# A change to a kernel

A Trainium2 kernel in Tile for eight cores. Each change is traced through the code before it is run; then its result is given, and at the end why.

## The inputs

From the reference program:

~~~python
kernel_name = 'mk_adaln_d1_jaxref_r8_442876'
~~~

The reference program's inputs, by name, type and shape, before any split over the cores:

~~~text
L0_attn_X: bfloat16 [4, 1024, 128]
L0_attn_Wq: bfloat16 [128, 128]
L0_attn_bq: bfloat16 [128]
L0_attn_Wk: bfloat16 [128, 128]
L0_attn_bk: bfloat16 [128]
L0_attn_Wv: bfloat16 [128, 128]
L0_attn_bv: bfloat16 [128]
L0_attn_Wo: bfloat16 [128, 128]
L0_attn_bo: bfloat16 [128]
L0_ffn_Wqkv: bfloat16 [6, 128, 3072]
L0_ffn_q_scale: bfloat16 [6, 64]
L0_ffn_k_scale: bfloat16 [6, 64]
L0_ffn_Wo: bfloat16 [6, 1024, 128]
L0_ffn_ln_g: bfloat16 [6, 128]
L0_ffn_ln_b: bfloat16 [6, 128]
L0_ffn_W1: bfloat16 [6, 128, 682]
L0_ffn_b1: bfloat16 [6, 682]
L0_ffn_W2: bfloat16 [6, 341, 128]
L0_ffn_b2: bfloat16 [6, 128]
L0_c: bfloat16 [4, 128]
L0_wmod: bfloat16 [128, 768]
~~~

## The kernel

This version passes the check below. Parts that the changes do not touch are left out, as marked.

~~~python
import numpy as np
import ml_dtypes
import concourse.bass as bass
from concourse import mybir
AF = mybir.ActivationFunctionType
ALU = mybir.AluOpType
bf = mybir.dt.bfloat16
f32 = mybir.dt.float32
T = 512
H = 34
W = H + T
NEG = -1e30
# ... lines 13 to 16 left out
def _tables():
# ... lines 18 to 22 left out
    sc = base[:, None] ** ((t[None, :] - 239.0) / 16.0)
    tabs = np.stack([np.cos(ang) * sc, np.sin(ang) * sc, np.cos(ang) / sc, np.sin(ang) / sc])
# ... lines 25 to 31 left out
    mask_h = np.tile(m, (1, 2))
# ... lines 33 to 42 left out
    cst = np.concatenate(
        [
            np.eye(128), mask, mask_h, sel, np.full((128, 128), 1.0 / 128), np.eye(128) - 1.0 / 128, np.roll(mask, 32, axis=0), selb,
# ... lines 46 to 58 left out
def kernel(tc, ins, outs):
    nc = tc.nc
    V, A, G, PE = nc.vector, nc.scalar, nc.gpsimd, nc.tensor
# ... lines 62 to 76 left out
    ):
# ... lines 78 to 112 left out
        ident = cst[:, 0:128]
        mask = cst[:, 128:224]
        mask_h = cst[:, 224:290]
# ... lines 116 to 139 left out
        flag = kp.tile([128, 1], f32, name="flag")
        gq.dma_start(out=flag[:], in_=flag_d[bass.ds(pid, 1), :].rearrange("o p -> p o"))
# ... lines 142 to 146 left out
        def load_wqk(l):
# ... lines 148 to 150 left out
            for w in range(2):
                G.tensor_copy(
# ... lines 153 to 166 left out
        for nm, src in (("qs", "L0_ffn_q_scale"), ("ks", "L0_ffn_k_scale")):
            for ab in range(2):
                dst = put(f"{nm}{ab}", 6)
                for g in range(4):
                    sp.dma_start(out=dst[:, 32 * g : 32 * g + 32], in_=ins[src][:, 32 * ab : 32 * ab + 32])
# ... lines 172 to 184 left out
        def token_norm(m):
            ks = slice(4 * m, 4 * m + 4)
# ... lines 187 to 191 left out
            A.activation(rs[:, ks], rs[:, ks], AF.Exp, scale=-0.5)
# ... lines 193 to 195 left out
        def load_vec():
            ps = smallt("ps_vec1", (128, 128), bf)
            PE.transpose(ps[:], R2[:], ident)
# ... lines 199 to 204 left out
        def modulation(mp, c_col, wmod_, mod_):
            e_ = mp.tile([128, 1], f32, name="e_")
            A.activation(e_[:], c_col, AF.Exp, scale=-1.0)
            V.tensor_scalar(e_[:], e_[:], 1.0, None, op0=ALU.add)
# ... lines 209 to 219 left out
            V.tensor_reduce(mod_[:], ps[:], op=ALU.add, axis=mybir.AxisListType.X)
            V.tensor_scalar(mod_[:, 1:5:3], mod_[:, 1:5:3], 1.0, None, op0=ALU.add)
            g_ = mod_[:, 2:6:3]
            sg = mp.tile([128, 2], f32, name="sg")
            ab_ = mp.tile([128, 2], f32, name="ab")
            V.tensor_scalar(sg[:], g_, 0.0, 2.0, op0=ALU.is_ge, op1=ALU.mult)
            V.tensor_scalar(sg[:], sg[:], -1.0, None, op0=ALU.add)
# ... lines 227 to 235 left out
        PE.transpose(ps[:], R[:], ident)
# ... lines 237 to 242 left out
        with tc.sbuf_pool(name="att", bufs=1) as ap, tc.sbuf_pool(name="attp", bufs=4) as app:
            hT = ap.tile([128, 1024], bf, name="hT")
            def hidden(m):
                ps = smallt("ps_hT", (128, 4, 128), bf)
                for k in range(4):
                    PE.transpose(ps[:, k, :], xn[:, 4 * m + k, :], ident)
                V.tensor_scalar(
                    hT[:, 512 * m : 512 * m + 512].rearrange("d (p t) -> d t p", t=4), ps[:], ca1, sa, op0=ALU.mult, op1=ALU.add
# ... lines 251 to 254 left out
            for i in (1, 0, 2):
                PE.transpose(ps[:, i, :], wat[:, i, :], ident)
# ... lines 257 to 266 left out
            G.memset(VA[:], 0.0)
            G.memset(wopad[:], 0.0)
            G.tensor_copy(wopad[:, :, :, 0:8], wat[:, 3, :].rearrange("d (u g e) -> d u g e", u=4, g=4))
# ... lines 270 to 272 left out
            def proj_k(u, m):
# ... lines 274 to 277 left out
                else:
                    V.tensor_scalar(KT[:, u, 512 * m : 512 * m + 512], ps[:], vcol("bk", u), None, op0=ALU.add)
            def proj_q(u):
                ps = smallt("ps_q")
                PE.matmul(ps[:], wpad[:, 0, u].rearrange("d g e -> d (g e)"), hT[:, 0:512], start=True, stop=True)
                V.tensor_scalar(QT[:, u, :], ps[:], vcol("bq", u), None, op0=ALU.add)
# ... lines 284 to 290 left out
            def busy(ps, n, cols=512):
                for _ in range(n):
                    PE.matmul(ps, ident, cst[:, 0:cols], start=True, stop=True, skip_group_check=True)
            def scores(h, u, kp_):
                sc = [bigt("sca"), bigt("scb")]
                for kk in range(2):
                    kb = 2 * kp_ + kk
                    for g in range(4):
                        r0 = slice(32 * g, 32 * g + 8)
                        PE.matmul(
                            sc[g // 2][:, g % 2, 256 * kk : 256 * kk + 256],
                            KT[r0, u, 128 * kb : 128 * kb + 128], QT[r0, u, 256 * h : 256 * h + 256],
                            start=True, stop=True, tile_position=(32 * g, 0), skip_group_check=True,
                        )
                for i in range(2):
                    p_ = app.tile([128, 2, 512], bf, name="pm", bufs=6)
                    A.activation(p_[:], sc[i][:], AF.Exp, scale=1.0 / float(np.sqrt(8.0)))
                    pm[h, u, kp_, i] = p_
            def values(h, u, kp_):
                if kp_ == 0:
                    acc[h, u] = smallt("acc", (128, 2, 256))
                for kk in range(2):
                    kb = 2 * kp_ + kk
                    for what in range(2):
                        for g in range(4):
                            PE.matmul(
                                acc[h, u][32 * g : 32 * g + 32, what, :], ones32[:] if what else VA[:, kb, 4 * u + g, :],
                                pm[h, u, kp_, g // 2][:, g % 2, 256 * kk : 256 * kk + 256],
                                start=(kb == 0 and what == 0), stop=(kb == 7), tile_position=(0, 32 * g), skip_group_check=True,
                            )
            def finish(h, u):
                hs = slice(256 * h, 256 * h + 256)
# ... lines 323 to 336 left out
            def out_a(h):
                hs = slice(256 * h, 256 * h + 256)
# ... lines 339 to 341 left out
                V.scalar_tensor_tensor(x1b[:, hs], ps[:], ga, xTb[:, hs], op0=ALU.mult, op1=ALU.add)
                V.scalar_tensor_tensor(X1[:, hs], ps[:], ga, xTb[:, hs], op0=ALU.mult, op1=ALU.add)
            def out_b(h):
                hs = slice(256 * h, 256 * h + 256)
# ... lines 346 to 352 left out
            def out_c(h):
                hs = slice(256 * h, 256 * h + 256)
# ... lines 355 to 357 left out
                A.activation(lv[:, hs], lv[:, hs], AF.Exp, scale=-0.5)
                if h == 1:
                    V.tensor_tensor(tail[:], xc[:, T - H : T], lv[:, T - H : T], op=ALU.mult)
                    V.tensor_scalar(tail[:], tail[:], cb1, sb_, op0=ALU.mult, op1=ALU.add)
                V.tensor_tensor(xc[:, hs], xc[:, hs], lv[:, hs], op=ALU.mult)
                V.tensor_scalar(x[:, hs], xc[:, hs], cb1, sb_, op0=ALU.mult, op1=ALU.add)
# ... lines 364 to 369 left out
            def tables(l):
                TC = TCs[l] = s2.tile([128, 2, 2, W], bf, name="TC")
                TS = TSs[l] = s2.tile([128, 2, 2, W], bf, name="TS")
                for w, nm in ((0, "qs"), (1, "ks")):
                    for ab in range(2):
                        G.tensor_scalar(TC[:, w, ab, :], tabs[:, 2 * w, :], vcol(f"{nm}{ab}", l), 1.0, op0=ALU.mult, op1=ALU.mult)
                    G.tensor_scalar(TS[:, w, 0, :], tabs[:, 2 * w + 1, :], nqs[:, 6 * w + l : 6 * w + l + 1], 1.0, op0=ALU.mult, op1=ALU.mult)
                    G.tensor_scalar(TS[:, w, 1, :], tabs[:, 2 * w + 1, :], vcol(f"{nm}0", l), 1.0, op0=ALU.mult, op1=ALU.mult)
# ... lines 378 to 386 left out
            vh = kp.tile([128, 8, 64], bf, name="VH0")
            flag64 = kp.tile([128, 64], bf, name="flag64")
            hsum_f = kp.tile([128, 32], bf, name="hsum_f")
            with tc.manual_schedule(engines={mybir.EngineType.PE, mybir.EngineType.Activation}):
# ... lines 391 to 395 left out
                scores(*steps[0])
                recs = {}
                for k, (h, u, k_) in enumerate(steps):
                    if k + 1 < 32:
                        scores(*steps[k + 1])
# ... lines 401 to 409 left out
                    if k == 9:
                        ps = smallt("ps_xT", (128, 4, 128), bf)
                        for i in range(4):
                            PE.transpose(ps[:, i, :], Xt[:, i, :], ident)
                        V.tensor_scalar(xTb[:].rearrange("d (p t) -> d t p", t=4), ps[:], gabo[:], None, op0=ALU.add)
                    if k == 19:
                        ps = smallt("ps_wo4", (128, 4, 128), bf)
                        for i in range(4):
                            PE.transpose(ps[:, i, :], wopad[:, i].rearrange("d g e -> d (g e)"), ident)
                        V.tensor_copy(woT[:], ps[:])
                    if k == 11:
# ... lines 421 to 426 left out
                        G.tensor_scalar(hsum_f[:], hsum, flag[:], None, op0=ALU.mult)
                        G.memset(flag64[:], 1.0)
                        G.tensor_scalar(flag64[:], flag64[:], flag[:], None, op0=ALU.mult)
# ... lines 430 to 435 left out
                    if k == 17:
# ... lines 437 to 443 left out
                        for c in range(3):
                            n = min(128, 341 - 128 * c)
                            dst = vcol(f"b1a{c}", 0, 12)[0:n]
                            V.tensor_tensor(dst, dst, ps[0:n, 2 * c : 2 * c + 2, :].rearrange("p a l -> p (a l)"), op=ALU.add)
                        for l in range(6):
                            G.tensor_scalar(w1_all[:, l, :], w1_all[:, l, :], vcol("lng", l), 1.0, op0=ALU.mult, op1=ALU.mult)
# ... lines 450 to 458 left out
        with (
            tc.sbuf_pool(name="wk", bufs=3) as wk,
            tc.sbuf_pool(name="wk1", bufs=1) as w1p,
        ):
            K = w1p.tile([128, 4, 2, T], bf, name="K")
            Q = w1p.tile([128, 4, 2, 32 + T], bf, name="Q")
            KH = w1p.tile([128, 4, 2, H], bf, name="KH")
# ... lines 466 to 471 left out
            def layer(l, x, xs, ev):
                def wview(w, u, ab):
                    return wqk[l][:, w, u, ab].rearrange("d g e -> d (g e)")
                TC, TS = TCs.pop(l), TSs.pop(l)
                slot = ev[:, bass.ds((pid // 2) * 2, 1), :].rearrange("p o f -> p (o f)")
                V.tensor_scalar(xs[64:128, 1 : H + 1], slot[64:128, :], flag[64:128], 1.0, op0=ALU.mult, op1=ALU.mult)
                V.tensor_scalar(xs[0:64, 1:H], slot[0:64, 1:H], flag[0:64], 1.0, op0=ALU.mult, op1=ALU.mult)
                xm = xs[:, H:W]
                sqs = {}
                def dest(u, w):
                    return Q[:, u, :, 32 : 32 + T] if w == 0 else K[:, u, :, :]
                Es = {}
                def unit(u, w):
# ... lines 485 to 488 left out
                    e = Es[u, w] = wk.tile([128, 2, 512], bf, name="E", bufs=6)
                    A.copy(e[:], ps[:])
                def square(u, w):
                    e = Es[u, w]
                    sq = sqs[u, w] = wk.tile([128, 2, 512], bf, name="sq", tag="sq", bufs=4)
                    if u in (1, 3):
                        A.activation(sq[:], e[:], AF.Square)
                    else:
                        (V if u == 0 else G).tensor_tensor(sq[:], e[:], e[:], op=ALU.mult)
                t2p = {}
                def rope_pool(u, w):
                    t2 = t2p[u, w] = wk.tile([128, 2, 512], bf, name="t2p", bufs=2)
                    for ab in range(2):
                        G.tensor_tensor(t2[:, ab, :], Es[u, w][:, 1 - ab, :], TS[:, w, ab, H:W], op=ALU.mult)
                def rope(u, w):
                    e = Es.pop((u, w))
                    t1 = wk.tile([128, 2, 512], bf, name="t1", tag="t1", bufs=2)
                    V.tensor_tensor(t1[:], e[:], TC[:, w, :, H:W], op=ALU.mult)
                    if u in (1, 3):
                        t2 = t2p.pop((u, w))
                    else:
                        t2 = wk.tile([128, 2, 512], bf, name="t2", bufs=2)
                        for ab in range(2):
                            V.tensor_tensor(t2[:, ab, :], e[:, 1 - ab, :], TS[:, w, ab, H:W], op=ALU.mult)
                    V.tensor_tensor(dest(u, w), t1[:], t2[:], op=ALU.add)
                def vproj(j, eng=None):
                    ps = smallt("ps_vj")
                    c0 = 1 if j < 0 else H + 64 * j
                    wv = wv_all[:, l].rearrange("d (a s f) -> d a s f", a=2, s=2)
                    for s in range(2):
# ... lines 519 to 525 stand in the diff
                    ssp = smallt("ssp")
                    for ab in range(2):
                        for w in range(2):
                            for s in range(2):
                                c0 = 32 * (2 * w + s)
                                PE.matmul(
                                    ssp[c0 : c0 + 32, :], sel, sqs[2 * pp + s, w][:, ab, :],
                                    start=(ab == 0), stop=(ab == 1), tile_position=(0, c0), skip_group_check=True,
                                )
                    return ssp
                def norms2(ssp):
                    mx = wk.tile([128, 512], f32, name="mx", bufs=1)
                    V.tensor_scalar(mx[:], ssp[:], 1e-24, None, op0=ALU.max)
                    A.activation(mx[:], mx[:], AF.Ln, scale=float(2.0**32))
                    nn = wk.tile([128, 512], bf, name="nn", bufs=2)
                    A.activation(nn[:], mx[:], AF.Exp, scale=-0.5)
                    return nn
                nbss = {}
                def spread(pp, nn, nbusy):
                    nbt = [bigt("nb0"), bigt("nb1")]
                    busy(nbt[0][:, 0, :], nbusy)
                    for s in range(2):
                        for w in range(2):
                            r0 = slice(64 * w + 32 * s, 64 * w + 32 * s + 32)
                            PE.matmul(nbt[s][:, w, :], selb[r0, :], nn[r0, :], start=True, stop=True, tile_position=(r0.start, 0))
                    for s in range(2):
                        nbs = nbss[pp, s] = wk.tile([128, 2, 512], bf, name="nbs", bufs=3)
                        A.mul(nbs[:], nbt[s][:], float(2.0**16))
                def scale(pp):
                    for s in range(2):
                        u = 2 * pp + s
                        nbs = nbss.pop((pp, s))
                        for w in range(2):
                            d_ = dest(u, w)
                            V.tensor_tensor(d_, d_, nbs[:, w : w + 1, :].to_broadcast([128, 2, 512]), op=ALU.mult)
                EH = wk.tile([128, 2, 4, 2, 33], bf, name="EH", bufs=1)
                def halo_unit():
                    psh = bigt("psh")
                    for w in range(2):
                        for u in range(4):
                            for ab in range(2):
                                PE.matmul(psh[:, w, 33 * (2 * u + ab) : 33 * (2 * u + ab) + 33], wview(w, u, ab), xs[:, 1:H], start=True, stop=True)
                    A.copy(EH[:].rearrange("p w u a f -> p w (u a f)"), psh[:, :, 0:264])
# ... lines 569 to 574 stand in the diff
                        for ab in range(2):
                            for w in range(2):
                                for s in range(2):
                                    c0 = 32 * (2 * w + s)
                                    PE.matmul(
                                        ssh[c0 : c0 + 32, pp, :], sel, sqh[:, w, 2 * pp + s, ab, :],
                                        start=(ab == 0), stop=(ab == 1), tile_position=(0, c0), skip_group_check=True,
                                    )
                    mxh = wk.tile([128, 2, 33], f32, name="mxh", bufs=1)
                    V.tensor_scalar(mxh[:], ssh[:], 1e-24, None, op0=ALU.max)
                    A.activation(mxh[:], mxh[:], AF.Ln, scale=float(2.0**32))
                    nnh = wk.tile([128, 2, 33], bf, name="nnh", bufs=1)
                    A.activation(nnh[:], mxh[:], AF.Exp, scale=-0.5)
                    return nnh
                def halo_scale(nnh):
                    nbh = [bigt("nbh0"), bigt("nbh1")]
                    nbhs = wk.tile([128, 2, 4, 33], bf, name="nbhs", bufs=1)
                    for pp in range(2):
                        for s in range(2):
                            for w in range(2):
                                r0 = slice(64 * w + 32 * s, 64 * w + 32 * s + 32)
# ... lines 596 to 618 stand in the diff
                    for c in range(4):
                        for g in range(4):
                            r0 = slice(32 * g, 32 * g + 32)
                            PE.matmul(
                                sc[g // 2][32 * c : 32 * c + 32, g % 2, 0:384].rearrange("p (j q) -> p j q", j=4), ident[r0, r0],
                                (mask if c % 2 == g % 2 else mask_r)[r0, :].unsqueeze(1).to_broadcast([32, 4, 96]),
                                start=True, stop=False, tile_position=(32 * g, 32 * c), skip_group_check=True,
                            )
                    for jj in range(4):
                        j = 4 * i + jj
                        n = 96 if j < 7 else 64
                        for ab in range(2):
                            for s in range(2):
                                for g in range(4):
                                    r0 = slice(32 * g, 32 * g + 32)
                                    PE.matmul(
                                        sc[g // 2][64 * s : 64 * s + 64, g % 2, 96 * jj : 96 * jj + n],
                                        K[r0, 2 * pp + s, ab, 64 * j : 64 * j + 64],
                                        Q[r0, 2 * pp + s, ab, 32 + 64 * j : 32 + 64 * j + n],
                                        start=False, stop=True, tile_position=(32 * g, 64 * s), skip_group_check=True,
                                    )
                    for gp in range(2):
                        p = wk.tile([128, 2, 4, 96], bf, name="P", bufs=8)
                        A.activation(p[:].rearrange("p i j q -> p i (j q)"), sc[gp][:, :, 0:384], AF.Exp, scale=8.0)
                        P[pp, i, gp] = p
# ... lines 644 to 665 stand in the diff
                    for j in range(8):
                        n = 96 if j < 7 else 64
                        for g in range(4):
                            PE.matmul(
                                dn[32 * g : 32 * g + 32, 64 * j : 64 * j + n], hsum, pblk(pp, g, j)[:, 0:n],
                                start=(j == 0), stop=True, tile_position=(0, 32 * g), skip_group_check=True,
                            )
                def dens_halo(pp):
                    for g in range(4):
                        PE.matmul(
                            dns[pp][32 * g : 32 * g + 32, 0:32], hsum_f[:], PH[:, g, pp, 1:33],
                            start=False, stop=True, tile_position=(0, 32 * g), skip_group_check=True,
                        )
                def dens_inv(pp):
                    ld = wk.tile([128, 512], f32, name="mx", bufs=1)
                    A.activation(ld[:], dns[pp][:], AF.Ln)
                    recd[pp] = wk.tile([128, 512], bf, name="recd", bufs=2)
                    A.activation(recd[pp][:], ld[:], AF.Exp, scale=-1.0)
                def dens_range(pp):
                    dn = dns.pop(pp)
                    V.tensor_reduce(rng_f[:, 0, l, pp : pp + 1], dn[:], op=ALU.max, axis=mybir.AxisListType.X)
                    V.tensor_reduce(rng_f[:, 1, l, pp : pp + 1], dn[:], op=ALU.min, axis=mybir.AxisListType.X)
                def values(pp, gg):
                    pv = pvs[pp, gg] = bigt("pv")
                    for j in range(-1, 8):
                        for e in range(2):
                            g = 2 * gg + e
                            for s in range(2):
                                if j < 0:
                                    continue
                                hs = slice(64 * s, 64 * s + 64)
                                n = 96 if j < 7 else 64
                                PE.matmul(
                                    pv[64 * e : 64 * e + 64, s, 64 * j : 64 * j + n], vt[hs, j, 4 * pp + g, :], pblk(pp, g, j)[hs, 0:n],
                                    start=(j == 0), stop=True, tile_position=(64 * s, 64 * e), skip_group_check=True,
                                )
                def values_halo(pp, gg):
                    for e in range(2):
                        g = 2 * gg + e
                        for s in range(2):
                            hs = slice(64 * s, 64 * s + 33)
                            PE.matmul(
                                pvs[pp, gg][64 * e : 64 * e + 64, s, 0:32], vh[hs, 4 * pp + g, :], PH[hs, g, pp, 1:33],
                                start=False, stop=True, tile_position=(64 * s, 64 * e), skip_group_check=True,
                            )
                nbv = {}
                def inv_spread(pp, gg, hf):
                    nb = nbv[pp, gg, hf] = smallt("nbv", (128, 2, 256))
                    rs_ = slice(64 * gg, 64 * gg + 64)
                    for s in range(2):
                        PE.matmul(
# ... lines 717 to 723 stand in the diff
                    nb = nbv.pop((pp, gg, hf))
                    V.tensor_tensor(attnT[:, 4 * pp + gg : 4 * pp + gg + 3 : 2, hs], pvs[pp, gg][:, :, hs], nb[:], op=ALU.mult)
                x1 = s2.tile([128, T], f32, name="x1", bufs=1)
                xs2 = s2.tile([128, T], bf, name="xs2", bufs=1)
                def query_m1():
                    nh = bigt("nh")
                    for k2 in (0, 4):
                        for pp in range(2):
                            for g in range(4):
                                for s in range(2):
                                    h0 = 64 * s
                                    col = 2 * pp + g // 2
                                    q0 = 64 * (g % 2)
                                    p1 = PH[h0 : h0 + 33, g, pp, 0:1]
                                    lt = vh[h0 : h0 + 33, 4 * pp + g, :] if k2 == 0 else flag64[h0 : h0 + 33, :]
                                    PE.matmul(nh[q0 : q0 + 64, s, k2 + col : k2 + col + 1], lt, p1, start=True, stop=True, tile_position=(h0, q0), skip_group_check=True)
                    rh = wk.tile([128, 2, 4], f32, name="rh", bufs=1)
                    V.tensor_scalar(rh[:], nh[:, :, 4:8], 1e-30, None, op0=ALU.max)
                    V.reciprocal(rh[:], rh[:])
                    aTh = wk.tile([128, 4, 2], bf, name="aTh", bufs=1)
                    V.tensor_tensor(aTh[:].rearrange("p c s -> p s c"), nh[:, :, 0:4], rh[:], op=ALU.mult)
                    return aTh
                def wo_m1(aTh):
                    ps = smallt("ps_wh", (128, 1))
                    for c in range(8):
                        pp, s, gg = c // 4, (c // 2) % 2, c % 2
                        PE.matmul(ps[:], wo_all[:, l, c, :], aTh[:, 2 * pp + gg, s : s + 1], start=(c == 0), stop=(c == 7))
                    V.tensor_tensor(xs2[64:128, 0:1], ps[64:128, :], xs[64:128, H : H + 1], op=ALU.add)
                def wo_first():
# ... lines 753 to 755 left out
                    V.tensor_tensor(x1[:], ps[:], x[:], op=ALU.add)
                def wo_half(hf):
                    c0, c1 = 256 * hf, 256 * hf + 256
# ... lines 759 to 761 left out
                    V.tensor_tensor(x1[:, c0:c1], ps[:], x1[:, c0:c1], op=ALU.add)
# ... lines 763 to 767 left out
                hn = wk.tile([128, T], bf, name="hn", tag="hn", bufs=1)
                lnsq = wk.tile([128, T], bf, name="lnsq", tag="lnsq", bufs=1)
                lnv = wk.tile([128, T], f32, name="lnv", tag="lnv", bufs=1)
                def ln(hf):
                    hs = slice(256 * hf, 256 * hf + 256)
# ... lines 773 to 779 left out
                    A.activation(lnv[:, hs], lnv[:, hs], AF.Exp, scale=-0.5)
                    V.tensor_tensor(hn[:, hs], ps[:], lnv[:, hs], op=ALU.mult)
                def ff_up(hn):
                    us, pss = [], []
                    for c in range(3):
# ... lines 785 to 790 left out
                        gl = wk.tile([128, T], bf, name="gl", bufs=3)
                        A.activation(gl[0:n, :], ps[0:n, 1, :], AF.Gelu, bias=vcol(f"b1g{c}", l)[0:n])
                        uu = wk.tile([128, T], bf, name="uu", bufs=3)
                        V.scalar_tensor_tensor(uu[0:n, :], ps[0:n, 0, :], vcol(f"b1a{c}", l)[0:n], gl[0:n, :], op0=ALU.add, op1=ALU.mult)
                        us.append((uu, n))
                    return us
                def ff_down(us):
# ... lines 798 to 802 left out
                    def put(dst, a, b):
                        V.scalar_tensor_tensor(dst, ps[:, a:b], b2, x1[:, a:b], op0=ALU.add, op1=ALU.add)
# ... lines 805 to 818 left out
                with tc.manual_schedule(engines={E_.PE, E_.Activation, E_.DVE}):
# ... lines 820 to 826 left out
                    rope_pool(1, 1)
                    rope(0, 0)
                    square(1, 0)
                    unit(2, 0)
                    square(1, 1)
                    unit(2, 1)
                    rope(0, 1)
                    ss0 = norms(0)
                    square(2, 0)
                    square(2, 1)
                    sqh = halo_unit()
                    nn0 = norms2(ss0)
                    rope(1, 0)
                    unit(3, 0)
                    rope_pool(3, 0)
                    vproj(1)
                    spread(0, nn0, 2)
                    rope(1, 1)
                    vproj(2, V)
                    unit(3, 1)
# ... lines 847 to 852 stand in the diff
                    rope(2, 0)
                    ss1 = norms(1)
                    nn1 = norms2(ss1)
                    scores(0, 1, 0)
                    rope(2, 1)
                    rope(3, 0)
                    spread(1, nn1, 0)
                    nnh = halo_norm(sqh)
                    rope(3, 1)
                    warm(0)
# ... lines 863 to 890 stand in the diff
                    dens_range(1)
                    values(1, 0)
                    values_halo(1, 0)
# ... lines 894 to 905 stand in the diff
                    ln(0)
                    ln(1)
                    if l < 3:
                        load_wqk(l + 3)
                    A.preload_act_table_set("gelu_and_others")
                    us = ff_up(hn)
                    if l < 5:
                        A.preload_act_table_set(LN_SET)
                    nxt = ff_down(us)
                if l < 5:
                    tables(l + 1)
                return xnew, xsn, nxt
            for l in range(6):
                x, xs, ev = layer(l, x, xs, ev)
            fin = wk.tile([128, 514], bf, name="fin", tag="sq", bufs=4)
            lo_, hi_ = float(2.0**-96), float(2.0**96)
            lof, hif = float(2.0**-60), float(2.0**60)
            ok = wk.tile([128, 256], f32, name="ok", tag="t1", bufs=2)
            V.memset(ok[:], 1.0)
            V.tensor_scalar(ok[:, 0:12], rng_f[:, 0], hif, None, op0=ALU.is_le)
# ... lines 926 to 935 left out
            V.tensor_scalar(okr[:], okr[:], -1.0, 1.0, op0=ALU.mult, op1=ALU.add)
            V.tensor_tensor(fin[:, 512:514], okr[:], okr[:], op=ALU.max)
            y = wk.tile([128, T], bf, name="y", tag="sq", bufs=4)
            V.scalar_tensor_tensor(y[:], x[:], gb, X1[:], op0=ALU.mult, op1=ALU.add)
            ps = smallt("ps_y", (128, 4, 128), bf)
            yv = y[:].rearrange("d (p t) -> d t p", t=4)
            for k in range(4):
                PE.transpose(ps[:, k, :], yv[:, k, :], ident)
# ... lines 944 to 959 left out
        def ln_cols(pool, src, n, out_f32):
# ... lines 961 to 971 left out
            A.activation(r_[:], r_[:], AF.Exp, scale=-0.5)
            V.tensor_tensor(out_f32, out_f32, r_[:], op=ALU.mult)
        def softmax_rows(pool, s_, n, scale, h, width):
            m_ = pool.tile([128, 1], f32, name="m_")
            V.tensor_reduce(m_[:], s_, op=ALU.max, axis=mybir.AxisListType.XY if n > 1 else mybir.AxisListType.X)
            V.tensor_scalar(m_[:], m_[:], -scale, None, op0=ALU.mult)
            p_ = pool.tile([128, width], bf, name="p_")
            A.activation(p_[:].rearrange("q (n k) -> q n k", n=n) if n > 1 else p_[:], s_, AF.Exp, bias=m_[:], scale=scale)
            return p_
        def again():
            with tc.sbuf_pool(name="again", bufs=1) as r1, tc.sbuf_pool(name="again2", bufs=2) as r2:
# ... lines 983 to 993 left out
                for i in range(4):
                    PE.transpose(ps[:, i, :], wat_[:, i, :], ident)
# ... lines 996 to 1040 left out
                with tc.For_i(0, 4, 1) as b:
# ... lines 1042 to 1045 left out
                    for k in range(8):
                        ps = smallt("ps_xt", (128, 128), bf)
                        PE.transpose(ps[:], Xt_[:, k, :], ident)
                        V.tensor_copy(xT[:, 128 * k : 128 * k + 128], ps[:])
                    for m in range(2):
                        cs = slice(512 * m, 512 * m + 512)
                        xh = r2.tile([128, 512], f32, name="xh")
                        ln_cols(r2, xT[:, cs], 512, xh[:])
                        V.tensor_scalar(hT_[:, cs], xh[:], mod_[:, 1:2], mod_[:, 0:1], op0=ALU.mult, op1=ALU.add)
                    for m in range(2):
                        cs = slice(512 * m, 512 * m + 512)
                        for u in range(4):
                            for i, (dst, bias) in enumerate(((QT_, "bq"), (KT_, "bk"))):
                                ps = smallt("ps_qk")
                                PE.matmul(ps[:], wpad_[:, i, u].rearrange("d g e -> d (g e)"), hT_[:, cs], start=True, stop=True)
                                V.tensor_scalar(dst[:, u, cs], ps[:], vcol(bias, u), None, op0=ALU.add)
# ... lines 1062 to 1066 left out
                    with tc.For_i(0, 8, 1) as t:
                        qb = r2.tile([128, 4, 128], bf, name="qb")
                        V.tensor_copy(qb[:], QT_[:, :, bass.ds(t * 128, 128)])
                        for u in range(4):
                            for g in range(4):
                                r0 = slice(32 * g, 32 * g + 8)
                                s_ = bigt("s_")
                                for m in range(2):
                                    PE.matmul(
                                        s_[:, m, :], qb[r0, u, :], KT_[r0, u, 512 * m : 512 * m + 512],
                                        start=True, stop=True, tile_position=(32 * g, 0),
# ... lines 1078 to 1080 left out
                                for k in range(8):
                                    PE.transpose(pt[:, k, :], p_[:, 128 * k : 128 * k + 128], ident)
# ... lines 1083 to 1091 left out
                        PE.transpose(ps[:], oa[:].rearrange("p h e -> p (h e)"), ident)
# ... lines 1093 to 1096 left out
                        V.tensor_scalar(o_[:], ps[:], vcol("bo"), mod_[:, 2:3], op0=ALU.add, op1=ALU.mult)
                        xq = r2.tile([128, 128], f32, name="xq")
                        V.tensor_copy(xq[:], xT[:, bass.ds(t * 128, 128)])
                        V.tensor_tensor(o_[:], o_[:], xq[:], op=ALU.add)
                        V.tensor_copy(X1s[:, bass.ds(t * 128, 128)], o_[:])
                    for m in range(2):
                        cs = slice(512 * m, 512 * m + 512)
                        xh = r2.tile([128, 512], f32, name="xh")
                        ln_cols(r2, X1s[:, cs], 512, xh[:])
                        V.tensor_scalar(
                            xcur[:, 33 + 512 * m : 545 + 512 * m], xh[:], mod_[:, 4:5], mod_[:, 3:4], op0=ALU.mult, op1=ALU.add
                        )
                    with tc.For_i(0, 6, 1) as l:
# ... lines 1110 to 1134 left out
                        with tc.For_i(0, 8, 1) as t:
# ... lines 1136 to 1142 left out
                            for u in range(4):
                                for w in range(2):
# ... lines 1145 to 1156 left out
                                    A.activation(n_[:], n_[:], AF.Ln, scale=float(2.0**32))
                                    A.activation(n_[:], n_[:], AF.Exp, scale=-0.5)
                                    V.tensor_scalar(n_[:], n_[:], float(2.0**16), None, op0=ALU.mult)
                                    for ab in range(2):
# ... lines 1161 to 1164 left out
                                        V.tensor_tensor(ta[:], ta[:], tb[:], op=ALU.add)
                                        V.tensor_tensor((Qb if w == 0 else Kb)[:, u, ab, :], ta[:], n_[:], op=ALU.mult)
                            for f in range(2):
                                fs = slice(512 * f, 512 * f + 512)
# ... lines 1169 to 1174 left out
                            for u in range(4):
                                for g in range(4):
                                    hd = 4 * u + g
                                    r0 = slice(32 * g, 32 * g + 32)
                                    ps = smallt("ps_s", (128, 160))
                                    for ab in range(2):
                                        PE.matmul(
                                            ps[:], Qb[r0, u, ab, 32:160], Kb[r0, u, ab, :],
                                            start=(ab == 0), stop=(ab == 1), tile_position=(32 * g, 0),
                                        )
                                    s_ = r2.tile([128, 160], f32, name="sl")
                                    V.scalar_tensor_tensor(s_[:], ps[:], 8.0, mk[:], op0=ALU.mult, op1=ALU.add)
                                    p_ = softmax_rows(r2, s_[:], 1, 1.0, hd, 160)
                                    pt = smallt("pt2", (128, 2, 128), bf)
                                    PE.transpose(pt[:, 0, :], p_[:, 32:160], ident)
                                    PE.transpose(pt[0:32, 1, :], p_[:, 0:32], ident)
# ... lines 1191 to 1201 left out
                            for c in range(8):
                                PE.transpose(ps[:, c, :], ob[:, 2 * c : 2 * c + 2, :].rearrange("p h d -> p (h d)"), ident)
# ... lines 1204 to 1208 left out
                            V.tensor_tensor(x1_[:], ps[:], xb[:, 33:161], op=ALU.add)
# ... lines 1210 to 1215 left out
                            hf = r2.tile([128, 128], f32, name="hf")
                            ln_cols(r2, xs_[:], 128, hf[:])
                            hb = r2.tile([128, 128], bf, name="hb")
                            V.tensor_copy(hb[:], hf[:])
                            us = []
                            for c in range(3):
# ... lines 1222 to 1230 left out
                                V.scalar_tensor_tensor(uu[0:n, :], ps[0:n, 0, :], lc[0:n, ia : ia + 1], gl[0:n, :], op0=ALU.add, op1=ALU.mult)
# ... lines 1232 to 1236 left out
                            V.scalar_tensor_tensor(x1_[:], ps[:], lc[:, ib : ib + 1], x1_[:], op0=ALU.add, op1=ALU.add)
# ... lines 1238 to 1240 left out
                    V.scalar_tensor_tensor(yb[:], xnx[:], mod_[:, 5:6], X1s[:], op0=ALU.mult, op1=ALU.add)
                    yo = r1.tile([128, 8, 128], bf, name="yo")
                    for k in range(8):
                        ps = smallt("ps_yb", (128, 128), bf)
                        PE.transpose(ps[:], yb[:, 128 * k : 128 * k + 128], ident)
# ... lines 1246 to 1252 left out
~~~

## The check

Each version is built for the chip and then run in the instruction-level simulator with its race detector on. The run must end, and the outputs must be finite and agree with the reference within bounds. A version can fail by a data race, a semaphore race, a deadlock, NaN or inf, wrong values, a read of memory that it has not written, or a refusal by the build. The simulator fills memory that was never written with NaN and refuses most reads of bytes that still belong to an earlier tile. Tile gives a tile its slot at its first write; tiles of one tag take their slots in the order in which the code first writes them, while other ready work may be reordered; a deadlock over slots is found when the kernel is built.

## Change 1, to the kernel above

~~~diff
--- before.py
+++ after.py
@@ -519,7 +519,7 @@
                         PE.matmul(ps[64 * s : 64 * s + 64, :], xs[:, c0 : c0 + 64], wv[:, :, s, :], start=True, stop=True, tile_position=(0, 64 * s))
                     pv3 = ps[:].rearrange("p (h d) -> p h d", h=8)
                     if j < 0:
-                        A.mul(vh[:], pv3, flag[:])
+                        V.tensor_scalar(vh[:], pv3, flag[:], None, op0=ALU.mult)
                     else:
                         V.tensor_copy(vt[:, j], pv3) if eng is V else A.copy(vt[:, j], pv3)
                 def norms(pp):
@@ -569,6 +569,21 @@
                     sqh = wk.tile([128, 2, 4, 2, 33], bf, name="sqh", bufs=1)
                     G.tensor_tensor(sqh[:], EH[:], EH[:], op=ALU.mult)
                     return sqh
+                RH = wk.tile([128, 2, 4, 2, 33], bf, name="RH", bufs=1)
+                def halo_rope():
+                    t1h = wk.tile([128, 2, 4, 2, 33], bf, name="t1h", bufs=1)
+                    for w in range(2):
+                        f = slice(32, 33) if w == 0 else slice(0, 33)
+                        n = 1 if w == 0 else 33
+                        tf = slice(1 + f.start, 1 + f.stop)
+                        for ab in range(2):
+                            G.tensor_tensor(
+                                t1h[:, w, :, ab, f], EH[:, w, :, ab, f], TC[:, w, ab : ab + 1, tf].to_broadcast([128, 4, n]), op=ALU.mult
+                            )
+                            G.tensor_tensor(
+                                RH[:, w, :, ab, f], EH[:, w, :, 1 - ab, f], TS[:, w, ab : ab + 1, tf].to_broadcast([128, 4, n]), op=ALU.mult
+                            )
+                        G.tensor_tensor(RH[:, w, :, :, f], RH[:, w, :, :, f], t1h[:, w, :, :, f], op=ALU.add)
                 def halo_norm(sqh):
                     ssh = smallt("ssh", (128, 2, 33))
                     for pp in range(2):
@@ -596,23 +611,8 @@
                                 PE.matmul(nbh[s][:, w, 33 * pp : 33 * pp + 33], selb[r0, :], nnh[r0, pp, :], start=True, stop=True, tile_position=(r0.start, 0))
                     for s in range(2):
                         A.mul(nbhs[:, :, s:4:2, :], nbh[s][:, :, 0:66].rearrange("p w (u f) -> p w u f", u=2), float(2.0**16))
-                    for ab in range(2):
-                        G.tensor_tensor(EH[:, :, :, ab, :], EH[:, :, :, ab, :], nbhs[:], op=ALU.mult)
-                    t1h = wk.tile([128, 2, 4, 2, 33], bf, name="t1h", bufs=1)
-                    t2h = wk.tile([128, 2, 4, 2, 33], bf, name="t2h", bufs=1)
-                    for w in range(2):
-                        f = slice(32, 33) if w == 0 else slice(0, 33)
-                        n = 1 if w == 0 else 33
-                        tf = slice(1 + f.start, 1 + f.stop)
-                        for ab in range(2):
-                            G.tensor_tensor(
-                                t1h[:, w, :, ab, f], EH[:, w, :, ab, f], TC[:, w, ab : ab + 1, tf].to_broadcast([128, 4, n]), op=ALU.mult
-                            )
-                            G.tensor_tensor(
-                                t2h[:, w, :, ab, f], EH[:, w, :, 1 - ab, f], TS[:, w, ab : ab + 1, tf].to_broadcast([128, 4, n]), op=ALU.mult
-                            )
-                        dst = Q[:, :, :, 31:32] if w == 0 else KH[:, :, :, 0:33]
-                        G.tensor_tensor(dst, t1h[:, w, :, :, f], t2h[:, w, :, :, f], op=ALU.add)
+                    G.tensor_tensor(Q[:, :, :, 31:32], RH[:, 0, :, :, 32:33], nbhs[:, 0, :, 32:33].unsqueeze(2).to_broadcast([128, 4, 2, 1]), op=ALU.mult)
+                    G.tensor_tensor(KH[:, :, :, 0:33], RH[:, 1], nbhs[:, 1].unsqueeze(2).to_broadcast([128, 4, 2, 33]), op=ALU.mult)
                 def scores(pp, i, nbusy):
                     sc = [bigt("sc0"), bigt("sc1")]
                     busy(sc[0][:, 0, :], nbusy)
@@ -644,22 +644,21 @@
                 def pblk(pp, g, j):
                     return P[pp, j // 4, g // 2][:, g % 2, j % 4, :]
                 PH = wk.tile([128, 4, 2, 33], bf, name="PH", bufs=2)
-                def halo_scores():
+                def halo_scores(pp):
                     sc = [bigt("sch0"), bigt("sch1")]
                     for g in range(4):
-                        PE.matmul(sc[g // 2][:, g % 2, 0:66], ident, mask_h[:, 0:66], start=True, stop=False, skip_group_check=True)
-                    for pp in range(2):
-                        for ab in range(2):
-                            for s in range(2):
-                                for g in range(4):
-                                    r0 = slice(32 * g, 32 * g + 32)
-                                    PE.matmul(
-                                        sc[g // 2][64 * s : 64 * s + 33, g % 2, 33 * pp : 33 * pp + 33],
-                                        KH[r0, 2 * pp + s, ab, 0:33], Q[r0, 2 * pp + s, ab, 31:64],
-                                        start=False, stop=True, tile_position=(32 * g, 64 * s), skip_group_check=True,
-                                    )
+                        PE.matmul(sc[g // 2][:, g % 2, 0:33], ident, mask_h[:, 0:33], start=True, stop=False, skip_group_check=True)
+                    for ab in range(2):
+                        for s in range(2):
+                            for g in range(4):
+                                r0 = slice(32 * g, 32 * g + 32)
+                                PE.matmul(
+                                    sc[g // 2][64 * s : 64 * s + 33, g % 2, 0:33],
+                                    KH[r0, 2 * pp + s, ab, 0:33], Q[r0, 2 * pp + s, ab, 31:64],
+                                    start=False, stop=True, tile_position=(32 * g, 64 * s), skip_group_check=True,
+                                )
                     for gp in range(2):
-                        A.activation(PH[:, 2 * gp : 2 * gp + 2].rearrange("p i a q -> p i (a q)"), sc[gp][:, :, 0:66], AF.Exp, scale=8.0)
+                        A.activation(PH[:, 2 * gp : 2 * gp + 2, pp, :], sc[gp][:, :, 0:33], AF.Exp, scale=8.0)
                 dns, pvs, recd = {}, {}, {}
                 def dens(pp):
                     dn = dns[pp] = smallt("dn")
@@ -717,7 +716,7 @@
                             nb[:, s, :], hsel[rs_, s, :], recd[pp][rs_, 256 * hf : 256 * hf + 256],
                             start=(s == 0), stop=True, tile_position=(64 * gg, 0), skip_group_check=True,
                         )
-                    nbs_ = nbv[pp, gg, hf] = wk.tile([128, 2, 256], f32, name="nbvs", bufs=2)
+                    nbs_ = nbv[pp, gg, hf] = wk.tile([128, 2, 256], bf, name="nbvs", bufs=4)
                     A.copy(nbs_[:], nb[:])
                 def normalise(pp, gg, hf):
                     hs = slice(256 * hf, 256 * hf + 256)
@@ -847,6 +846,7 @@
                     rope_pool(3, 1)
                     square(3, 0)
                     square(3, 1)
+                    halo_rope()
                     scale(0)
                     vproj(3)
                     scores(0, 0, 0)
@@ -863,28 +863,28 @@
                     halo_scale(nnh)
                     vproj(4)
                     vproj(5)
-                    vproj(6)
-                    vproj(7)
-                    scale(1)
-                    scores(1, 0, 0)
-                    vproj(0)
-                    vproj(-1)
                     dens(0)
-                    scores(1, 1, 0)
-                    halo_scores()
+                    halo_scores(0)
                     dens_halo(0)
                     dens_inv(0)
+                    scale(1)
+                    halo_scores(1)
+                    scores(1, 0, 0)
+                    vproj(6, V)
+                    vproj(7, V)
+                    vproj(0, V)
+                    scores(1, 1, 0)
+                    vproj(-1)
                     dens_range(0)
                     values(0, 0)
                     values_halo(0, 0)
-                    for hf in range(2):
-                        inv_spread(0, 0, hf)
-                        normalise(0, 0, hf)
                     values(0, 1)
                     values_halo(0, 1)
                     for hf in range(2):
-                        inv_spread(0, 1, hf)
-                        normalise(0, 1, hf)
+                        for gg in range(2):
+                            inv_spread(0, gg, hf)
+                        for gg in range(2):
+                            normalise(0, gg, hf)
                     dens(1)
                     dens_halo(1)
                     dens_inv(1)
@@ -894,12 +894,12 @@
                     values(1, 1)
                     values_halo(1, 1)
                     wo_first()
-                    aTh = query_m1()
                     for hf in range(2):
                         for gg in range(2):
                             inv_spread(1, gg, hf)
                         for gg in range(2):
                             normalise(1, gg, hf)
+                    aTh = query_m1()
                     wo_m1(aTh)
                     wo_half(0)
                     wo_half(1)
~~~

### Trace

1. Hunks in order.
 - `vproj`: the `vh` write moves from `A.mul` to `V.tensor_scalar` with scalar `flag[:]`.
 - New tile `RH` and `halo_rope()`: rotates `EH` on GpSimd before normalisation. Tiles `t1h`, `RH`.
 - `halo_scale`: loses the in-place scaling of `EH` and the rotation; two GpSimd multiplies write `Q[..., 31:32]` and `KH`. `t2h` goes.
 - `halo_scores(pp)`: one half per call, columns 0:33 of each bank, into `PH[:, .., pp, :]`.
 - `nbvs`: f32 x 2 bufs becomes bf16 x 4.
 - Call order: `halo_rope` after `square(3, 1)`; `dens(0)` and `halo_scores(0)` earlier; four `vproj` calls later, three now copied on V; both `values(0, gg)` before the inverse spreads; `query_m1` after the last `normalise`.

2. `V.tensor_scalar(vh[:], pv3, flag[:], None, op0=ALU.mult)`. `pv3` is [128,8,64] f32 in PSUM, `vh` is [128,8,64] bf16 in SBUF, `flag` is [128,1] f32 in SBUF. There is one PSUM tensor input and the pointer scalar does not count, so the PSUM limit on VectorE inputs is kept. The multiply gives the same value as before. Readers of `vh` are `values_halo` and `query_m1`, both after `vproj(-1)` in the new order: `values_halo(0, 0)` follows `dens_range(0)`, which follows `vproj(-1)`.

3. `halo_rope`: who writes its inputs? `EH` is written by `A.copy(EH[:]...)` in `halo_unit()`, called before `square(3, 1)`. `TC`, `TS` are the layer's tables, popped at its start. For w=0: f=32:33, n=1, tf=33:34; `t1h[:, 0, :, ab, 32:33]` and `RH[:, 0, :, ab, 32:33]` are written for ab=0 and 1. For w=1: f=0:33, tf=1:34, n=33. The add reads exactly those slices: `RH[:, w, :, :, f]` and `t1h[:, w, :, :, f]`. No NaN column is touched: the rest of `RH[:, 0]` is never read, since the later read is `RH[:, 0, :, :, 32:33]`. The add is in place with identical patterns, so each element is read before its own write; no offset overlap exists.

4. Does GpSimd ordering matter for `RH` write then `RH` read? Every operand covers all 128 partitions, so core k reads partitions core k wrote, and Tile adds the waits. Next layer's `RH` (bufs=1) waits for the last multiply of this one.

5. Is rotating before normalising equal to the old order? `nbhs` is [128, w, u, 33], without an `ab` index. Rotation combines `ab` and `1 - ab` on the same partition, w, u and column, so the factor comes out of the sum. The norm still comes from `sqh`, the square of unrotated `EH`; `EH` is now never changed, so no order against `sqh` matters. The main path also multiplies `dest(u, w)` by `nbs` after `rope`. Zero halos give 0 times a finite factor near 1e12, hence 0.

6. Shapes of the two multiplies. `Q[:, :, :, 31:32]` is [128,4,2,1]; `nbhs[:, 0, :, 32:33]` is [128,4,1], unsqueezed [128,4,1,1], broadcast [128,4,2,1]. `KH[:, :, :, 0:33]` is [128,4,2,33]; `nbhs[:, 1]` becomes [128,4,1,33] then [128,4,2,33]. Each has three free dims (steps 33, 0, 1 for the broadcast), within the three-dim tensor_tensor layout that the Trainium skill's scalar-operand page names. All are SBUF, so GpSimd is allowed. `nbhs` is fully written: s=0 fills u=0,2 and s=1 fills u=1,3.

7. `halo_scores(pp)`. `mask_h` is `np.tile(m, (1, 2))`, 66 columns, so 0:33 equals the mask that 33:66 carried for pp=1. The start matmul covers all 128 partitions and columns 0:33 of bank g%2 of `sc[g // 2]`. The eight accumulating steps per ab write rows 64s to 64s+32. Four g give four different banks, so different row tiles do not meet in one bank; s=0 and s=1 in a bank share a row tile. The `has_written` bits were set by the mask matmul on all quadrants, so ab=0 and ab=1 both add. Rows 33..63 keep the mask, as `dens_halo` over all partitions needs.

8. Exponent: `PH[:, 2 * gp : 2 * gp + 2, pp, :]` is [128,2,33] and `sc[gp][:, :, 0:33]` is [128,2,33]. Before `dens_halo(0)` both gp are written for pp=0. `query_m1` reads both pp, after both calls.

9. Are Q and KH ready? `halo_scores(0)` reads `Q[.., 31:64]` for u=0,1: column 31 from `halo_scale`, columns 32..63 scaled by `scale(0)`, called earlier. `halo_scores(1)` needs `scale(1)`, which stands directly before it. `dens(0)` needs P[0,0] and P[0,1], from `scores(0, 0, 0)` and `scores(0, 1, 0)`, both earlier.

10. Slots, with PE, ACT and DVE kept in program order. `dn` of `dens(0)` is now held until `dens_range(0)`, while `vproj(6)`, `(7)`, `(0)`, `(-1)` each take a `smallt`. Could `vproj(7)` demand the slot of `dn`, whose release comes on V after its own copy? The definition of `smallt` is left out. Slots come from a free pool, so one slot besides `dn` suffices: each vproj tile is freed by its V copy before the next. V order is `scale(1)`, copies 6, 7, 0, -1, `dens_range(0)`; none waits on a later PE item. A strict rotation over two slots would jam here, and the printed lines do not show one.

11. `bigt`: old code held `pv(1,0)`, `pv(1,1)` and then took `nh`, with their readers later, so at least three slots exist. New: `sch0`, `sch1` are freed by ACT before the next pair; `pv(0,0)` and `pv(0,1)` are held, with no other `bigt` before `normalise(0, ..)` frees them. `nh` now comes after the last `normalise`, needing less than before.

12. `nbvs`: per hf, two `inv_spread` then two `normalise`; two live tiles out of four. Bytes: 2 x 2048 equals 4 x 1024, and `RH` replaces `t2h` at the same size. Value: `recd` is already bf16; if `hsel` (left out) selects, the copy loses nothing, otherwise one bf16 rounding before a bf16 `attnT`. `normalise` still has one PSUM and one SBUF input.

13. `values(0, 0)` reads `vt` for j=0..7; `vproj(0)`, `(6)`, `(7)` precede it. `dens_inv(0)` uses the `mx` slot, last used by `norms2(ss1)` earlier. `wo_first` follows all `normalise(0, ..)`; `wo_m1` follows `query_m1`. ACT reads `dn` before V does, ordered by Tile.

14. No fault was found on the printed lines. The riskiest new access is `dn` held across four `vproj` tiles, closed by the free pool and by `V.tensor_copy(vt[:, j], pv3) if eng is V` (for `vproj(-1)` the `V.tensor_scalar`), which releases each tile at once. The forecast is a pass, with residual risk of a slot deadlock.

Verdict before the run: it passes the check (chance of passing: 84 in 100).

### Result

The version passed the check.

## Why change 1 passed

A near version produced NaN or inf:

~~~text
concourse.bass_interp.WorkerFailure: Worker process crashed during simulation: 2 (exit code 1), 4 (exit code 1), 6 (exit code 1), 8 (exit code 1)
Worker 2 raised bass_rust.NonfiniteError: dt.float32@sch0_3102_set:[[1024, 128], [512, 2], [1, 66]]_acted has 31 nonfinite elements, 0.18347537878787878%
(The other workers' errors are in this exception's `raised`, and on stderr.)
~~~

From that version to this one:

~~~diff
--- before.py
+++ after.py
@@ -645,20 +645,19 @@
                     return P[pp, j // 4, g // 2][:, g % 2, j % 4, :]
                 PH = wk.tile([128, 4, 2, 33], bf, name="PH", bufs=2)
-                def halo_scores():
+                def halo_scores(pp):
                     sc = [bigt("sch0"), bigt("sch1")]
                     for g in range(4):
-                        PE.matmul(sc[g // 2][:, g % 2, 0:66], ident, mask_h[:, 0:66], start=True, stop=False, skip_group_check=True)
-                    for pp in range(2):
-                        for ab in range(2):
-                            for s in range(2):
-                                for g in range(4):
-                                    r0 = slice(32 * g, 32 * g + 32)
-                                    PE.matmul(
-                                        sc[g // 2][64 * s : 64 * s + 33, g % 2, 33 * pp : 33 * pp + 33],
-                                        KH[r0, 2 * pp + s, ab, 0:33], Q[r0, 2 * pp + s, ab, 31:64],
-                                        start=False, stop=True, tile_position=(32 * g, 64 * s), skip_group_check=True,
-                                    )
+                        PE.matmul(sc[g // 2][:, g % 2, 0:33], ident, mask_h[:, 0:33], start=True, stop=False, skip_group_check=True)
+                    for ab in range(2):
+                        for s in range(2):
+                            for g in range(4):
+                                r0 = slice(32 * g, 32 * g + 32)
+                                PE.matmul(
+                                    sc[g // 2][64 * s : 64 * s + 33, g % 2, 0:33],
+                                    KH[r0, 2 * pp + s, ab, 0:33], Q[r0, 2 * pp + s, ab, 31:64],
+                                    start=False, stop=True, tile_position=(32 * g, 64 * s), skip_group_check=True,
+                                )
                     for gp in range(2):
-                        A.activation(PH[:, 2 * gp : 2 * gp + 2].rearrange("p i a q -> p i (a q)"), sc[gp][:, :, 0:66], AF.Exp, scale=8.0)
+                        A.activation(PH[:, 2 * gp : 2 * gp + 2, pp, :], sc[gp][:, :, 0:33], AF.Exp, scale=8.0)
                 dns, pvs, recd = {}, {}, {}
                 def dens(pp):
@@ -866,8 +865,9 @@
                     vproj(5)
                     dens(0)
-                    halo_scores()
+                    halo_scores(0)
                     dens_halo(0)
                     dens_inv(0)
                     scale(1)
+                    halo_scores(1)
                     scores(1, 0, 0)
                     vproj(6, V)
~~~

Moving the halo scores forward could most easily break whether the `Q` columns they read are already normalised. For pair `pp`, the halo matmul takes `Q[r0, 2 * pp + s, ab, 31:64]`. `halo_scale` writes column 31 already normalised. Columns 32 to 63 come from `rope` and are normalised in place only by `scale(pp)`. For units 2 and 3 that is `scale(1)`.

The near version called one `halo_scores()` for both pairs before `scale(1)`. Its pp=1 matmuls read bytes that had been written but were still raw rotated projections, so no dependency was missing: Tile orders conflicting accesses in the order the code writes them. `AF.Exp` with `scale=8.0` then overflowed.

The message names `sch0` after its activation, shape 128 x 2 x 66. 31 of 16896 elements is the printed 0.1835 %. It does not name columns, but the pp=0 half reads normalised values in both versions, which leaves the pp=1 half. Four workers of eight failed; likely they are the cores with a nonzero `flag`, since a zero halo gives zero `KH`.

The passing version splits the call. `halo_scores(0)` reads units 0 and 1, normalised earlier by `scale(0)`, and `halo_scores(1)` stands directly after `scale(1)`. The rule, that a read gets what the code last wrote before it, is how Tile tracks dependencies; that `scale(1)` must come first is read from the code. Moving the rotation ahead of the norm is sound because `nbhs` has no `ab` index.

On a chip. No chip run of this version is shown, and a pass in the simulator leaves that open.

The trace in hindsight. The forecast was right. Step 9 decided it: it traced column 31 to `halo_scale`, columns 32..63 to `scale(0)`, and found that `halo_scores(1)` needs `scale(1)`, which stands before it. The near version's nonfinite elements confirm that need. Step 14 ranked the held `dn` as riskiest instead, while the near run broke on the scaling order. Step 10 rested on the left-out `smallt`; the pass settles that no slot deadlock arises in the build, not how many slots there are. Step 12 left `hsel` open; the pass shows only that the bf16 `nbvs` stays within the check's bounds.

To carry over. When a block that reads a buffer for several units is moved ahead of an in-place normalisation, list for each unit and column range which call normalised it; early raw values raise no ordering error and can overflow the next `Exp`.
